# Per-batch 64×64 blocks for the score and mixing matmuls of the layer-0 expert attention on the tensor engine

A Trainium2 kernel in raw Bass, reviewed for correctness before it was run.

## The reference

~~~python
import numpy as np
import jax
import jax.numpy as jnp
def _softmax(x, axis=-1):
    return jax.nn.softmax(x, axis=axis)
def _gelu(x):
    return jax.nn.gelu(x, approximate=True)
def _silu(x):
    return jax.nn.silu(x)
def _sigmoid(x):
    return jax.nn.sigmoid(x)
def _layernorm(x, axis=-1, eps=1e-05):
    m = jnp.mean(x, axis=axis, keepdims=True)
    v = jnp.var(x, axis=axis, keepdims=True)
    return (x - m) / jnp.sqrt(v + eps)
def _scatter_add(tgt, idx, src, axis=0):
    return tgt.at[idx].add(src)
def _segment_sum(src, seg, n):
    return jax.ops.segment_sum(src, seg, n)
kernel_name = 'mk_flamingo_gated_d2_seqx_r8_ba2725'
def setup_inputs(seed: int=0):
    np.random.seed(seed)
    _w = jnp.asarray
    def _rec_inputs():
        import jax
        import jax.numpy as jnp
        _rk = jax.random.key(seed)
        x = 7.22e-05 + 1 * jax.random.normal(jax.random.fold_in(_rk, 1), (4, 512, 128), jnp.float32)
        _lenS = 512 - jax.random.randint(jax.random.fold_in(_rk, 7), (4,), 0, max(1, 512 // 4) + 1, jnp.int32)
        _lenS2 = 32 - jax.random.randint(jax.random.fold_in(_rk, 8), (4,), 0, max(1, 32 // 4) + 1, jnp.int32)
        _ctx_1024P = jax.random.normal(jax.random.fold_in(_rk, 11), (4, 16, 128), jnp.float32)
        _ctx_1024c = jax.random.dirichlet(jax.random.fold_in(_rk, 511), 0.3 * jnp.ones((16,), jnp.float32), (4, 32))
        _ctx_1024t = jnp.einsum('bsk,bkd->bsd', _ctx_1024c, _ctx_1024P)
        _ctx_1024t = _ctx_1024t * jax.lax.rsqrt(jnp.mean(jnp.square(_ctx_1024t)) + 1e-12) * 0.953939
        ctx_1024 = 4.13588e-05 + 0.999923 * (_ctx_1024t + 0.3 * jax.random.normal(jax.random.fold_in(_rk, 611), (4, 32, 128), jnp.float32))
        _validS = jnp.arange(512)[None, :] < _lenS[:, None]
        _validS2 = jnp.arange(32)[None, :] < _lenS2[:, None]
        _causal = jnp.tril(jnp.ones((512, 512), dtype=bool))
        mask_SxS2_bk0 = jnp.logical_not(jnp.broadcast_to(_validS2[0:1, :], (512, 32)))
        _g = jax.random.normal(jax.random.fold_in(_rk, 9001), (2, 2), jnp.float32)
        _g = jnp.sign(_g) * jnp.maximum(jnp.abs(_g), 1.0) + (_g == 0) * 1.0
        g_xattn = _g[0]
        g_ffn = _g[1]
        return (x, ctx_1024, mask_SxS2_bk0, g_xattn, g_ffn)
    x, ctx_1024, mask_SxS2_bk0, g_xattn, g_ffn = _rec_inputs()
    def _L0_xattn_setup():
        import jax, jax.numpy as jnp
        import numpy as np
        EMBED_DIM = 128
        B, QL, KL = (4, 256, 256)
        key = jax.random.key(seed)
        k1, k2, k3, k4 = jax.random.split(key, 4)
        hidden_states = jax.random.normal(k1, (B, QL, EMBED_DIM), dtype=jnp.float32)
        decoder_hidden_states = jax.random.normal(k2, (B, KL, EMBED_DIM), dtype=jnp.float32)
        Wq = jax.random.normal(k3, (EMBED_DIM, EMBED_DIM), dtype=jnp.float32) * (1.0 / np.sqrt(EMBED_DIM))
        Wkv = jax.random.normal(k4, (EMBED_DIM, 2 * EMBED_DIM), dtype=jnp.float32) * (1.0 / np.sqrt(EMBED_DIM))
        return {'hidden_states': hidden_states, 'decoder_hidden_states': decoder_hidden_states, 'Wq': Wq, 'Wkv': Wkv}
    _L0_xattn_all = _L0_xattn_setup()
    _L0_xattn_in = {k: v for k, v in _L0_xattn_all.items() if k in ('Wq', 'Wkv')}
    del _L0_xattn_all
    def _L0_ffn_setup():
        import math
        import jax, jax.numpy as jnp
        import numpy as np
        E = 8
        H = 128
        HP = 128
        SPARSITY = 8
        N_ROTATE = 64
        ROPE_BASE = 10000.0
        def _rope(x, pos):
            half = N_ROTATE // 2
            inv_freq = 1.0 / ROPE_BASE ** (jnp.arange(half, dtype=jnp.float32) * 2.0 / N_ROTATE)
            ang = pos.astype(jnp.float32)[..., None] * inv_freq
            sin, cos = (jnp.sin(ang), jnp.cos(ang))
            x1, x2 = (x[..., :half], x[..., half:])
            return jnp.concatenate([x1 * cos - x2 * sin, x2 * cos + x1 * sin], axis=-1)
        key = jax.random.key(seed)
        k1, k2, k3, k4 = jax.random.split(key, 4)
        B, T = (4, 1024)
        X = jax.random.normal(k1, (B, T, H), dtype=jnp.float32)
        Wr = jax.random.uniform(k2, (E, H), minval=-1 / math.sqrt(H), maxval=1 / math.sqrt(H), dtype=jnp.float32)
        bq = 1 / math.sqrt(3 * HP)
        Wqkv = jax.random.uniform(k3, (E, H, 3 * HP), minval=-bq, maxval=bq, dtype=jnp.float32)
        bo = 1 / math.sqrt(H * E)
        Wo = jax.random.uniform(k4, (E, HP, H), minval=-bo, maxval=bo, dtype=jnp.float32)
        return {'X': X, 'Wr': Wr, 'Wqkv': Wqkv, 'Wo': Wo}
    _L0_ffn_all = _L0_ffn_setup()
    _L0_ffn_in = {k: v for k, v in _L0_ffn_all.items() if k in ('Wr', 'Wqkv', 'Wo')}
    del _L0_ffn_all
    def _L1_xattn_setup():
        import jax, jax.numpy as jnp
        import numpy as np
        B, S, DIM, H = (4, 256, 128, 16)
        HD = DIM // H
        SCALE = HD ** (-0.5)
        def _heads(x):
            b, s, _ = x.shape
            return x.reshape(b, s, H, HD).transpose(0, 2, 1, 3)
        key = jax.random.key(seed)
        ks = jax.random.split(key, 7)
        init = 0.02
        return {'query': jax.random.normal(ks[0], (B, S, DIM), dtype=jnp.float32), 'key': jax.random.normal(ks[1], (B, S, DIM), dtype=jnp.float32), 'value': jax.random.normal(ks[2], (B, S, DIM), dtype=jnp.float32), 'attn_mask': jnp.tril(jnp.ones((S, S), dtype=bool)), 'Wq': jax.random.normal(ks[3], (DIM, DIM), dtype=jnp.float32) * init, 'Wk': jax.random.normal(ks[4], (DIM, DIM), dtype=jnp.float32) * init, 'Wv': jax.random.normal(ks[5], (DIM, DIM), dtype=jnp.float32) * init, 'Wo': jax.random.normal(ks[6], (DIM, DIM), dtype=jnp.float32) * init}
    _L1_xattn_all = _L1_xattn_setup()
    _L1_xattn_in = {k: v for k, v in _L1_xattn_all.items() if k in ('Wq', 'Wk', 'Wv', 'Wo')}
    del _L1_xattn_all
    def _L1_ffn_setup():
        import jax, jax.numpy as jnp
        import numpy as np
        LN_EPS = 1e-05
        def _swiglu(h, w_gate_up, w_down):
            gu = h @ w_gate_up.T
            gate, up = jnp.split(gu, 2, axis=-1)
            return jax.nn.silu(gate) * up @ w_down.T
        key = jax.random.key(seed)
        ks = jax.random.split(key, 6)
        d_model, d_ff, E = (128, 512, 8)
        shared_d_ff = d_ff // 4
        routed_d_ff = d_ff - shared_d_ff
        B, S = (4, 256)
        x = jax.random.normal(ks[0], (B, S, d_model), dtype=jnp.float32)
        ln_gamma = jnp.ones((d_model,), jnp.float32)
        ln_beta = jnp.zeros((d_model,), jnp.float32)
        router_w = jax.random.normal(ks[1], (E, d_model), jnp.float32) * 0.02
        gate_up_w = jax.random.normal(ks[2], (E, 2 * routed_d_ff, d_model), jnp.float32) * (1.0 / np.sqrt(d_model))
        down_w = jax.random.normal(ks[3], (E, d_model, routed_d_ff), jnp.float32) * (1.0 / np.sqrt(routed_d_ff))
        shared_gate_up_w = jax.random.normal(ks[4], (2 * shared_d_ff, d_model), jnp.float32) * (1.0 / np.sqrt(d_model))
        shared_down_w = jax.random.normal(ks[5], (d_model, shared_d_ff), jnp.float32) * (1.0 / np.sqrt(shared_d_ff))
        return dict(x=x, ln_gamma=ln_gamma, ln_beta=ln_beta, router_w=router_w, gate_up_w=gate_up_w, down_w=down_w, shared_gate_up_w=shared_gate_up_w, shared_down_w=shared_down_w)
    _L1_ffn_all = _L1_ffn_setup()
    _L1_ffn_in = {k: v for k, v in _L1_ffn_all.items() if k in ('ln_gamma', 'ln_beta', 'router_w', 'gate_up_w', 'down_w', 'shared_gate_up_w', 'shared_down_w')}
    del _L1_ffn_all
    return {'x': x, 'ctx_1024': ctx_1024, 'mask_SxS2_bk0': mask_SxS2_bk0, 'g_xattn': g_xattn, 'g_ffn': g_ffn, 'L0_xattn_Wq': _L0_xattn_in['Wq'], 'L0_xattn_Wkv': _L0_xattn_in['Wkv'], 'L0_ffn_Wr': _L0_ffn_in['Wr'], 'L0_ffn_Wqkv': _L0_ffn_in['Wqkv'], 'L0_ffn_Wo': _L0_ffn_in['Wo'], 'L1_xattn_Wq': _L1_xattn_in['Wq'], 'L1_xattn_Wk': _L1_xattn_in['Wk'], 'L1_xattn_Wv': _L1_xattn_in['Wv'], 'L1_xattn_Wo': _L1_xattn_in['Wo'], 'L1_ffn_ln_gamma': _L1_ffn_in['ln_gamma'], 'L1_ffn_ln_beta': _L1_ffn_in['ln_beta'], 'L1_ffn_router_w': _L1_ffn_in['router_w'], 'L1_ffn_gate_up_w': _L1_ffn_in['gate_up_w'], 'L1_ffn_down_w': _L1_ffn_in['down_w'], 'L1_ffn_shared_gate_up_w': _L1_ffn_in['shared_gate_up_w'], 'L1_ffn_shared_down_w': _L1_ffn_in['shared_down_w']}
def reference(x, ctx_1024, mask_SxS2_bk0, g_xattn, g_ffn, L0_xattn_Wq, L0_xattn_Wkv, L0_ffn_Wr, L0_ffn_Wqkv, L0_ffn_Wo, L1_xattn_Wq, L1_xattn_Wk, L1_xattn_Wv, L1_xattn_Wo, L1_ffn_ln_gamma, L1_ffn_ln_beta, L1_ffn_router_w, L1_ffn_gate_up_w, L1_ffn_down_w, L1_ffn_shared_gate_up_w, L1_ffn_shared_down_w):
    import jax
    import jax.numpy as jnp
    def _L0_xattn_ref(hidden_states, decoder_hidden_states, Wq, Wkv):
        import jax, jax.numpy as jnp
        import numpy as np
        EMBED_DIM = 128
        B, QL, KL = (4, 256, 256)
        d = Wq.shape[0]
        scale = 1.0 / np.sqrt(d)
        query = hidden_states @ Wq
        kv = decoder_hidden_states @ Wkv
        key, value = jnp.split(kv, 2, axis=-1)
        scores = jnp.einsum('bqd,bkd->bqk', query, key) * scale
        w = jax.nn.softmax(scores, axis=-1)
        return jnp.einsum('bqk,bkd->bqd', w, value)
    def _L0_ffn_ref(X, Wr, Wqkv, Wo):
        import math
        import jax, jax.numpy as jnp
        import numpy as np
        E = 8
        H = 128
        HP = 128
        SPARSITY = 8
        N_ROTATE = 64
        ROPE_BASE = 10000.0
        def _rope(x, pos):
            half = N_ROTATE // 2
            inv_freq = 1.0 / ROPE_BASE ** (jnp.arange(half, dtype=jnp.float32) * 2.0 / N_ROTATE)
            ang = pos.astype(jnp.float32)[..., None] * inv_freq
            sin, cos = (jnp.sin(ang), jnp.cos(ang))
            x1, x2 = (x[..., :half], x[..., half:])
            return jnp.concatenate([x1 * cos - x2 * sin, x2 * cos + x1 * sin], axis=-1)
        B, T, _ = X.shape
        k = min(max(T // SPARSITY, 2), T)
        logits = jax.nn.sigmoid(jnp.einsum('bth,eh->bte', X, Wr))
        topk_vals, topk_I = jax.lax.top_k(logits.transpose(0, 2, 1), k)
        idx_flat = topk_I.reshape(B, E * k)
        Xg = jnp.take_along_axis(X, idx_flat[:, :, None], axis=1).reshape(B, E, k, H)
        QKV = jnp.einsum('beki,eij->bekj', Xg, Wqkv)
        Q, K, V = jnp.split(QKV, 3, axis=-1)
        Q = jnp.concatenate([_rope(Q[..., :N_ROTATE], topk_I), Q[..., N_ROTATE:]], axis=-1)
        K = jnp.concatenate([_rope(K[..., :N_ROTATE], topk_I), K[..., N_ROTATE:]], axis=-1)
        M = topk_I[..., :, None] >= topk_I[..., None, :]
        scores = jnp.einsum('bekd,bemd->bekm', Q, K) / math.sqrt(HP)
        scores = jnp.where(M, scores, -jnp.inf)
        A = jax.nn.softmax(scores, axis=-1)
        AV = jnp.einsum('bekm,bemd->bekd', A, V)
        AV = AV * topk_vals[..., None]
        Xpre = jnp.einsum('bekj,eji->beki', AV, Wo)
        out = jnp.zeros((B, T, H), dtype=X.dtype)
        out = out.at[jnp.arange(B)[:, None], idx_flat].add(Xpre.reshape(B, E * k, H))
        return out
    def _L1_xattn_ref(query, key, value, attn_mask, Wq, Wk, Wv, Wo):
        import jax, jax.numpy as jnp
        import numpy as np
        B, S, DIM, H = (4, 256, 128, 16)
        HD = DIM // H
        SCALE = HD ** (-0.5)
        def _heads(x):
            b, s, _ = x.shape
            return x.reshape(b, s, H, HD).transpose(0, 2, 1, 3)
        q = _heads(query @ Wq.T)
        k = _heads(key @ Wk.T)
        v = _heads(value @ Wv.T)
        logits = jnp.einsum('bhqd,bhkd->bhqk', q, k) * SCALE
        mask = attn_mask[None, None, :, :]
        masked = jnp.where(mask, logits, -1000000000.0)
        weights = jax.nn.softmax(masked, axis=-1)
        weights = weights * mask.astype(weights.dtype)
        denom = jnp.maximum(weights.sum(axis=-1, keepdims=True), 1e-09)
        weights = weights / denom
        out = jnp.einsum('bhqk,bhkd->bhqd', weights, v)
        out = out.transpose(0, 2, 1, 3).reshape(query.shape[0], query.shape[1], -1)
        return out @ Wo.T
    def _L1_ffn_ref(x, ln_gamma, ln_beta, router_w, gate_up_w, down_w, shared_gate_up_w, shared_down_w):
        import jax, jax.numpy as jnp
        import numpy as np
        LN_EPS = 1e-05
        def _swiglu(h, w_gate_up, w_down):
            gu = h @ w_gate_up.T
            gate, up = jnp.split(gu, 2, axis=-1)
            return jax.nn.silu(gate) * up @ w_down.T
        B, S, D = x.shape
        E = router_w.shape[0]
        top_k = 2
        xt = x.reshape(-1, D)
        mu = jnp.mean(xt, axis=-1, keepdims=True)
        var = jnp.mean(jnp.square(xt - mu), axis=-1, keepdims=True)
        normed = (xt - mu) * jax.lax.rsqrt(var + LN_EPS) * ln_gamma + ln_beta
        logits = normed.astype(jnp.float32) @ router_w.T
        probs = jax.nn.softmax(logits, axis=-1)
        top_v, top_i = jax.lax.top_k(probs, top_k)
        gates = jax.nn.softmax(top_v, axis=-1)
        comb = jnp.sum(jax.nn.one_hot(top_i, E, dtype=gates.dtype) * gates[..., None], axis=1)
        out = jnp.zeros_like(normed)
        for e in range(E):
            y = _swiglu(normed, gate_up_w[e], down_w[e])
            out = out + comb[:, e, None] * y
        out = out + _swiglu(normed, shared_gate_up_w, shared_down_w)
        return out.reshape(B, S, D)
    x = x + jnp.tanh(g_xattn[0]) * _L0_xattn_ref(_layernorm(x, axis=-1), ctx_1024, L0_xattn_Wq, L0_xattn_Wkv)
    x = x + jnp.tanh(g_ffn[0]) * _L0_ffn_ref(_layernorm(x, axis=-1), L0_ffn_Wr, L0_ffn_Wqkv, L0_ffn_Wo)
    x = x + jnp.tanh(g_xattn[1]) * _L1_xattn_ref(_layernorm(x, axis=-1), ctx_1024, ctx_1024, mask_SxS2_bk0, L1_xattn_Wq, L1_xattn_Wk, L1_xattn_Wv, L1_xattn_Wo)
    x = x + jnp.tanh(g_ffn[1]) * _L1_ffn_ref(_layernorm(x, axis=-1), L1_ffn_ln_gamma, L1_ffn_ln_beta, L1_ffn_router_w, L1_ffn_gate_up_w, L1_ffn_down_w, L1_ffn_shared_gate_up_w, L1_ffn_shared_down_w)
    return x
_drawn_inputs = setup_inputs
def setup_inputs(seed=0):
    import zlib
    import numpy as np
    out = dict(_drawn_inputs(seed))
    spreads = {'g_ffn': (-1.0, 0.2), 'L1_ffn_ln_gamma': (1.0, 0.2), 'L1_ffn_ln_beta': (0.0, 0.1)}
    factors = {}
    for name, (base, spread) in spreads.items():
        noise = np.random.default_rng([zlib.crc32(name.encode()), seed]).standard_normal(out[name].shape)
        drawn = base * np.exp(spread * noise) if base else spread * noise
        out[name] = jnp.asarray(drawn.astype(out[name].dtype))
    for name, factor in factors.items():
        out[name] = (out[name] * factor).astype(out[name].dtype)
    return out
~~~

## The kernel before

This version passed the check below.

Parts that the change does not touch are left out, as marked.

~~~python
from contextlib import ExitStack
import numpy as np
import concourse.bass as bass
from concourse import mybir
F32 = mybir.dt.float32
F16 = mybir.dt.float16
BF16 = mybir.dt.bfloat16
I32 = mybir.dt.int32
U32 = mybir.dt.uint32
ALU = mybir.AluOpType
ACT = mybir.ActivationFunctionType
AX = mybir.AxisListType
ds = bass.ds
P = 128
B, S, D = 4, 512, 128
T = S // P
NT = B * T
KC = 32
E = 8
J = S // E
H = 16
HD = D // H
HC = P // KC
NC = H // HC
NROT = 64
FF = 384
FC = FF // P
NF = 2 * FC
WS = 256.0
TP = 2 * P
REG = B * S + TP
TILES = (2 * B * S + E * (TP - 1)) // TP
ROUNDS = -(-TILES // 4)
TTAB = 4 * ROUNDS + 8
PAY_W = D + 3
LN_EPS = 1e-5
TOPV = -3.0e38
NQ = 2 * D + D + 1
W_QK = 0
W_GU = W_QK + E * 2 * D
W_DN = W_GU + E * 2 * FF
W_SG = W_DN + E * FC * D
W_SD = W_SG + 2 * D
W_END = W_SD + D
CH = 512
CHUNKS = -(-W_END // CH)
SH = 2
EARLY = 12
AT_ONCE = 3
WLOAD = 4
WRING = 3 * WLOAD
NX = E * B // 2
TAB_BANK = (2, 6, 5, 7)
A_EVERY = 3
A_PE = {"xt": 6, "scores": 8, "et": 10, "mix": 12, "xt2": 21, "logits": 22}
A_ACT = {"norm": 2, "xt_out": 3, "exp": 6, "et_out": 7, "norm2": 15, "xt2_out": 18, "high": 61}
A_DVE = {"stats": -23, "shift": 13, "sum": 13, "add": 18, "logits_out": 41}
A_POOL = {"rstd": -44, "rstd2": 11, "low": 28}
X_EVERY = 3
X_PE = {"project": 0, "turn": 6, "scores": 6.5, "et": 11, "mix": 14}
X_ACT = {"rows": 2, "turn_out": 4.5, "exp": 6, "et_out": 10.5, "high": 15}
X_DVE = {"rotate": 0, "max": 6, "scale": 7, "low": 16}
C_EVERY = 1
C_PE = {"first_key": -5.25, "scatter": -5.2, "keys": -5.1, "xt": 0.5, "scores": 1.6, "et": 3, "pv": 4, "ot": 5.5, "w": 6, "turn": 9.1,
        "logits": 10.5, "rank": 11.4}
C_ACT = {"early_chunk": -4.9, "keys_out": -4.8, "last_key_out": -1.95, "first_norm": -1.9, "chunk": -1.15, "norm": 1.1, "xt_out": 1.8, "exp": 3.2, "e1t": 4.5, "ont": 6.5, "norm2": 8,
         "high": 8.6, "turn_out": 10.8, "exp_logits": 11.4}
C_DVE = {"residual": -4.8, "shift": 1.9, "over_sum": 4.4, "add": 6.3, "affine": 7.6, "low": 8.9,
         "shift_logits": 10.4, "route": 10.9, "slots": 12}
C_POOL = {"rstd": -4.6, "early_low": -5.3, "low": -0.9, "rstd2": 6.5, "send": 12.5, "send2": 16.1}
C_FIRST = 3
C_ID, C_HM, C_HR, C_S, C_STP, C_EREG, C_I8, C_P8, C_2T = 0, 128, 144, 160, 208, 256, 264, 272, 280
C_END = C_2T + NT
G_ID, G_IOTA, G_TRIG, G_COMB, G_TRI, G_ONE = 0, 128, 192, 704, 832, 960
G_END = 1088
def skewed(n, every, at):
    return [(stage, i) for _, i, stage in sorted((every * i + slot, i, stage) for stage, slot in at.items() for i in range(n))]
def build(nc, x_in, ctx_in, mask_in, gx_in, gf_in, wq0_in, wkv0_in, wr0_in, wv0_in, wo0_in, wk1_in,
          wq1_in, wv1_in, wo1_in, gamma_in, beta_in, router_in, wbig_in, c32_in, c16_in, cbf_in,
          pad_in, out):
    disp = nc.dram_tensor("dispatched_rows", ((E + 1) * REG, PAY_W), F32).ap()
    ytok = nc.dram_tensor("expert_rows", (2 * B * S, D), F32).ap()
# ... lines 83 to 85 left out
    with ExitStack() as ctx:
        def sb(name, shape, dt=F32):
            return ctx.enter_context(nc.sbuf_tensor(name, shape, dt))
        def sem(name):
            return ctx.enter_context(nc.semaphore(name))
        psum = ctx.enter_context(nc.psum_tensor("bank", [P, 8 * 512], F32))
# ... lines 92 to 115 left out
        qk = region_w[:, 0:8 * D].rearrange("p (q h d) -> p q h d", q=4, h=2)
        qkt = region_w[:, E * D:E * D + 8 * P].rearrange("p (q n) -> p q n", q=4)
        wk1 = sb("wk1", [P, D])
        wq1 = sb("wq1", [P, D])
# ... lines 120 to 156 left out
        selt = sb("chosen_t", [P, P], F16)
        esl, etl = (region_k[:, i, :].rearrange("p (q n) -> p q n", q=4) for i in (1, 2))
        vv = xh
        rpa = region_k[:, 0, 0:4 * D].rearrange("p (q h d) -> p q h d", q=4, h=2)
        top8 = sb("top8", [B * E, 8])
# ... lines 162 to 225 left out
        HB = 2 * FF
# ... lines 227 to 297 left out
        qk_turned_out = sem("qk_turned_out")
        slot_scores = sem("slot_scores")
        slot_max = sem("slot_max")
        slot_exp = sem("slot_exp")
# ... lines 302 to 440 left out
        def _(act):
# ... lines 442 to 456 left out
            def split_high(i):
                if i % WLOAD == 0:
                    act.wait_ge(w_loaded[i // WLOAD], 16)
                n = min(CH, W_END - i * CH)
                r = slice(i % WRING * CH, i % WRING * CH + n)
                act.activation(wf[:, r], wf[:, r], ACT.Copy, scale=WS).then_inc(a_link, 1)
                act.wait_ge(a_link, i + 1)
# ... lines 464 to 515 left out
            for stage, n in skewed(NX, X_EVERY, X_ACT):
                q = n % 4
                if stage == "rows":
# ... lines 519 to 521 left out
                    act.activation(qk[:, q, :, NROT:D], bank[n % 2][:, D:2 * D].rearrange("p (h d) -> p h d", h=2),
                                   ACT.Copy, scale=1.0 / WS)
                    act.activation(vv[:, q, :], bank[n % 2][:, 2 * D:3 * D], ACT.Copy, scale=1.0 / WS)
                    act.activation(lsl[:, q:q + 1], bank[n % 2][:, 3 * D:3 * D + 1], ACT.Exp, scale=-1.0 / WS).then_inc(rows_out, 1)
                elif stage == "turn_out":
                    act.wait_ge(qk_turned, n + 1)
                    wait(act, slot_scores, n - 3)
                    act.activation(qkt[:, q, :], bank[2 + n % 2][:, 0:2 * P], ACT.Copy, scale=D ** -0.25).then_inc(qk_turned_out, 1)
                elif stage == "exp":
                    act.wait_ge(slot_max, n + 1)
# ... lines 532 to 534 left out
                elif stage == "et_out":
                    act.wait_ge(slot_exp_turned, n + 1)
                    wait(act, slot_mixed, n - 3)
                    act.activation(etl[:, q, :], bank[4 + n % 2][:, P:2 * P], ACT.Copy).then_inc(slot_exp_out, 1)
                elif stage == "high" and q == 3:
                    g = n // 4
# ... lines 541 to 622 left out
        def _(pool):
# ... lines 624 to 632 left out
            def rstd_of(b, ready, done):
                n = slice(b * T, (b + 1) * T)
                pool.wait_ge(ready, b + 1)
                pool.tensor_scalar(nmr[:, n], mv[:, n, 0], -1.0, 0.0, ALU.mult, ALU.add)
# ... lines 637 to 639 left out
            def split_low(i):
                pool.wait_ge(w_high_done, i + 1)
                n = min(CH, W_END - i * CH)
                r = slice(i % WRING * CH, i % WRING * CH + n)
                c = slice(i * CH, i * CH + n)
                pool.tensor_tensor(wl[:, c], wf[:, r], wh[:, c], ALU.subtract).then_inc(w_low_done, 1)
            for stage, b in skewed(B, A_EVERY, A_POOL):
                n = slice(b * T, (b + 1) * T)
                if stage == "rstd":
                    rstd_of(b, pre0_stats, pre0_rstd)
# ... lines 650 to 700 left out
            for n in range(TILES):
                pool.wait_ge(dest_ready, n + 1)
                pool.wait_ge(rows_ready, n + 1)
                for h in range(2):
                    pool.indirect_dma_start(ytok, bass.IndirectOffsetOnAxis(dst[:, n, h:h + 1].bitcast(U32), 0),
                                            yv[n % 4][:, h * D:(h + 1) * D], None,
                                            bounds_check=2 * B * S - 1, oob_is_err=False).then_inc(rows_sent[n % 4], 16)
            pool.wait_ge(sh_added, B)
            n = slice((B - 1) * T, NT)
            for c in range(2):
                pool.wait_ge(last_gated, c + 1)
# ... lines 712 to 715 left out
        def _(dve):
# ... lines 717 to 731 left out
            for stage, b in skewed(B, A_EVERY, A_DVE):
# ... lines 733 to 735 left out
                elif stage == "shift":
                    s3 = bank[2][:, 0:T * KC].rearrange("p (t k) -> p t k", k=KC)
                    dve.wait_ge(cross0_scores, b + 1)
                    link(dve.tensor_reduce(nm[:, b, :], s3, AX.X, ALU.max, negate=True))
                    dve.tensor_tensor(es[:, b, :, :], s3, bc(nm[:, b, :], KC), ALU.add).then_inc(cross0_shifted, 1)
                elif stage == "sum":
# ... lines 742 to 786 left out
            for stage, n in skewed(NX, X_EVERY, X_DVE):
# ... lines 788 to 801 left out
                elif stage == "max":
                    dve.wait_ge(slot_scores, n + 1)
                    wait(dve, slot_exp, n - 3)
                    dve.tensor_reduce(nms[:, q:q + 1], bank[4 + n % 2][:, 0:P], AX.X, ALU.max, negate=True).then_inc(slot_max, 1)
                elif stage == "scale":
                    dve.wait_ge(slot_exp, n + 1)
# ... lines 808 to 827 left out
            for stage, t in skewed(NT, C_EVERY, C_DVE):
                b = t // T
                n = slice(b * T, (b + 1) * T)
                if stage == "residual" and t % T == 0:
                    dve.wait_ge(scattered, b + 1)
# ... lines 833 to 835 left out
                elif stage == "shift":
                    s3 = bank[1][:, :].rearrange("p (h k) -> p h k", k=KC)
                    dve.wait_ge(cross1_scores, t + 1)
                    link(dve.tensor_reduce(nm1[:, t % 2, :], s3, AX.X, ALU.max, negate=True))
                    wait(dve, cross1_exp_turned, t - 1)
                    dve.tensor_tensor(e1[:, t % 2, :].rearrange("p (h k) -> p h k", k=KC), s3, bc(nm1[:, t % 2, :], KC),
# ... lines 842 to 872 left out
                elif stage == "shift_logits" and t % T == T - 1:
                    l3 = bank[6][:, 0:T * E].rearrange("p (t e) -> p t e", e=E)
                    dve.wait_ge(route_logits, b + 1)
                    link(dve.tensor_reduce(rmax[:, :], l3, AX.X, ALU.max, negate=True))
                    dve.tensor_tensor(prob[:, n, :], l3, bc(rmax[:, :], E), ALU.add).then_inc(route_shifted, 1)
                elif stage == "route" and t % T == T - 1:
# ... lines 879 to 953 left out
                dve.wait_ge(rows_loaded[n % 4], n // 4 * 16 + 16)
                dve.scalar_tensor_tensor(dst[:, n, :], xd[:, n % 4, :, D + 1], te[:, n:n + 1], xd[:, n % 4, :, D],
                                         ALU.is_equal, ALU.add).then_inc(dest_ready, 1)
            slot_dest(0)
            slot_dest(1)
            for s in range(TILES + 2):
                v = s % 2
                if s < TILES:
                    dve.wait_ge(silu_done, s + 1)
                    dve.wait_ge(up_made, s + 1)
                    wait(dve, hidden_low, s - 1)
                    dve.scalar_tensor_tensor(hid[:, v, :], gu_ps[v][:, HB:2 * HB], 1.0 / WS, sil[:, v, :],
                                             ALU.mult, ALU.mult).then_inc(hidden_done, 1)
                if s + 2 < TILES:
                    slot_dest(s + 2)
                if 0 <= s - 2:
                    n = s - 2
                    dve.wait_ge(down_made, n + 1)
                    wait(dve, rows_sent[n % 4], n // 4 * 32)
                    dve.tensor_scalar(yv[n % 4], bank[7][:, 0:TP], 1.0 / WS, None, ALU.mult).then_inc(rows_ready, 1)
                if s < TILES:
                    dve.wait_ge(hidden_high, s + 1)
                    dve.tensor_tensor(hsplit[:, v, HB:2 * HB], hid[:, v, :], hsplit[:, v, 0:HB],
                                      ALU.subtract).then_inc(hidden_low, 1)
            dve.wait_ge(top2_exp, 1)
            link(dve.tensor_scalar(gden[:, :], gexp[:, :], 1.0, None, ALU.add))
            link(dve.reciprocal(gden[:, :], gden[:, :]))
            dve.tensor_scalar(gate[:, :, 0], gden[:, :], tg[:, 3:4], None, ALU.mult)
            dve.scalar_tensor_tensor(gate[:, :, 1], gexp[:, :], tg[:, 3:4], gden[:, :], ALU.mult, ALU.mult).then_inc(gates_done, 1)
            dve.wait_ge(gates_done, 1)
            shared_dve(SH, B)
            for b in range(B - 1):
                dve.wait_ge(x_loaded[b], 32)
                for c in range(2):
                    for t in range(b * T, (b + 1) * T):
                        last = dve.scalar_tensor_tensor(x[:, t, :], yk[:, t, c * D:(c + 1) * D], gate[:, t, c:c + 1],
                                                        x[:, t, :], ALU.mult, ALU.add)
                    if c == 0:
                        link(last)
                last.then_inc(sum_done, 1)
        @block.tensor
        def _(pe):
            def mm(o, l, r, start=True, stop=True):
                return pe.matmul(o, l, r, start=start, stop=stop)
            pe.wait_ge(ctx_loaded, 48)
            ctxt = ctxr[:, :, 0, :]
            mm(bank[7][:, 0:B * KC], wkv0[:, 0:D], ctxt).then_inc(k0_made, 1)
            for b in range(B):
                mm(bank[6][0:KC, b * D:(b + 1) * D], ctxr[:, b, 0, :], wkv0[:, D:2 * D])
            pe.wait_ge(k0_out, 1)
            mm(bank[7][:, P:P + B * KC], wq0[:, :], k0t[:, :]).then_inc(wqk0_made, 1)
            for stage, b in skewed(B, A_EVERY, A_PE):
                n0 = b * T
                if stage == "xt":
                    pe.wait_ge(pre0_normed, b + 1)
                    pe.wait_ge(c32_loaded, 16)
                    if b >= 2:
                        pe.wait_ge(pre0_turned_out, b - 1)
                    for t in range(T):
                        last = pe.transpose(bank[b % 2][:, t * P:(t + 1) * P], xh[:, n0 + t, :], ident)
                    last.then_inc(pre0_turned, 1)
                elif stage == "scores":
                    pe.wait_ge(pre0_turned_out, b + 1)
                    pe.wait_ge(wqk0_out, 1)
                    if b >= 1:
                        pe.wait_ge(cross0_shifted, b)
                    for t in range(T):
                        last = mm(bank[2][:, t * KC:(t + 1) * KC], xt[:, b, t * P:(t + 1) * P], wk0[:, b, :])
                    last.then_inc(cross0_scores, 1)
                elif stage == "et":
                    pe.wait_ge(cross0_exp, b + 1)
                    if b >= 1:
                        pe.wait_ge(cross0_exp_out, b)
                    for t in range(T):
                        last = pe.transpose(bank[3][0:KC, t * P:(t + 1) * P], es[:, b, t, :], ident)
                    last.then_inc(cross0_exp_turned, 1)
                elif stage == "mix":
                    pe.wait_ge(cross0_exp_out, b + 1)
                    pe.wait_ge(v0_out, 1)
                    if b >= 2:
                        pe.wait_ge(sel_stats, b - 1)
                    for t in range(T):
                        last = mm(bank[4 + b % 2][:, t * D:(t + 1) * D], et0[:, b, t * P:(t + 1) * P], v0[:, b, :])
                    last.then_inc(cross0_mixed, 1)
                elif stage == "xt2":
                    pe.wait_ge(sel_normed, b + 1)
                    pe.wait_ge(pre0_turned_out, min(b + 3, B))
                    if b >= 2:
                        pe.wait_ge(sel_turned_out, b - 1)
                    for t in range(T):
                        last = pe.transpose(bank[b % 2][:, t * P:(t + 1) * P], xh[:, n0 + t, :], ident)
                    last.then_inc(sel_turned, 1)
                elif stage == "logits":
                    pe.wait_ge(sel_turned_out, b + 1)
                    pe.wait_ge(gates_loaded, 48)
                    if b >= 1:
                        pe.wait_ge(sel_logits_out, b)
                    for t in range(T):
                        last = mm(bank[6][:, t * E:(t + 1) * E], xt[:, b, t * P:(t + 1) * P], wr0[:, :])
                    last.then_inc(sel_logits, 1)
            pe.wait_ge(sel_logits_out, B)
            for t in range(T):
                last = pe.transpose(bank[0][0:B * E, t * P:(t + 1) * P], lg[:, t, :, :].rearrange("p b e -> p (b e)"), ident)
            last.then_inc(logit_rows, 1)
            pe.wait_ge(vo0_loaded, 32)
            for e in range(E):
                last = mm(bank[4 + e // 4][:, (e % 4) * D:(e % 4 + 1) * D], wv0[:, e, :], wo0[:, e, :])
                if e % 4 == 3:
                    last.then_inc(vwo_made, 1)
            pe.wait_ge(layer1_loaded, 128)
            mm(bank[2][:, 0:B * KC], wk1[:, :], ctxt)
            for b in range(B):
                last = mm(bank[3][:, b * D:(b + 1) * D], ctxr[:, b, :, :].rearrange("p r k -> p (r k)"), wv1[:, :])
            last.then_inc(kv1_made, 1)
            pe.wait_ge(slot_rows_made, 1)
            for t in range(T):
                last = pe.transpose(bank[1][:, t * B * E:(t + 1) * B * E], sel[:, t * P:(t + 1) * P], ident[0:B * E, 0:B * E])
            last.then_inc(slot_rows_turned, 1)
            pe.wait_ge(c16_loaded, 32)
            pe.wait_ge(chosen_out, 1)
            tri, one = c16[:, G_TRI:G_TRI + P], c16[:, G_ONE:G_ONE + P]
            for t in range(T):
                o = bank[1][:, P + t * B * E:P + (t + 1) * B * E]
                last = mm(o, tri, selt[:, t * B * E:(t + 1) * B * E], True, t == 0)
                for u in range(t):
                    last = mm(o, one, selt[:, u * B * E:(u + 1) * B * E], False, u == t - 1)
            last.then_inc(slots_counted, 1)
            pe.wait_ge(sel_low, B)
            pe.wait_ge(vwo_scaled, 3)
            pe.wait_ge(v1_out, 1)
            for b in range(B):
                g = 3 * (b % 2)
                for t in range(T):
                    n = b * T + t
                    pe.wait_ge(one_hot_made, n + 1)
                    if t == 0 and b >= 2:
                        pe.wait_ge(gathered_out, 2 * (b - 1))
                        pe.wait_ge(trig_out, b - 1)
                    for h, lhs in ((0, xs[:, 0, n, :]), (1, xs[:, 1, n, :]), (2, c16[:, G_TRIG + t * D:G_TRIG + (t + 1) * D])):
                        last = mm(bank[g + h][:, :], lhs, pick[:, n, :], start=t == 0, stop=t == T - 1)
                    if t == T - 1:
                        last.then_inc(gathered, 1)
                    if n >= 2:
                        pe.wait_ge(one_hot_turned_out, n - 1)
                    for p in range(E // 2):
                        last = mm(bank[6 + t % 2][:, p * P:(p + 1) * P], pick[:, n, p * P:(p + 1) * P], ident16)
                    last.then_inc(one_hot_turned, 1)
            pe.wait_ge(trig_out, B)
            pe.wait_ge(gathered_out, 2 * (B - 1))
            pe.wait_ge(one_hot_turned_out, NT)
            for q in range(4):
                for u in range(4):
                    e, h = 2 * q + u // 2, u % 2
                    last = mm(bank[TAB_BANK[q]][:, u * P:(u + 1) * P], trg[:, e, 2 * h:2 * h + 2, :].rearrange("p b j -> p (b j)"),
                              c16[:, G_COMB:G_COMB + P])
                last.then_inc(tables_made, 1)
            pe.wait_ge(gathered_out, 2 * B)
            pe.wait_ge(w_low_done, 4)
            pe.wait_ge(vwo_split, 1)
            for stage, n in skewed(NX, X_EVERY, X_PE):
                q, e, h = n % 4, n // 2, n % 2
                if stage == "project":
                    wait(pe, rows_out, n - 1)
                    xa, xb = (xg[:, i, e, 2 * h:2 * h + 2, :].rearrange("p b j -> p (b j)") for i in range(2))
                    c = slice(W_QK + 2 * D * e, W_QK + 2 * D * (e + 1))
                    for c0, w, wa, wb in ((0, 2 * D, wh[:, c], wl[:, c]), (2 * D, D + 1, vwh[:, e, :], vwl[:, e, :])):
                        o = bank[n % 2][:, c0:c0 + w]
                        mm(o, xa, wa, True, False)
                        mm(o, xa, wb, False, False)
                        last = mm(o, xb, wa, False, True)
                    last.then_inc(qkv_made, 1)
                elif stage == "turn":
                    pe.wait_ge(tables_out, 2)
                    pe.wait_ge(tables_out_late, 2)
                    pe.wait_ge(rope_done, n + 1)
                    pe.wait_ge(rows_out, n + 1)
                    wait(pe, qk_turned_out, n - 1)
                    for i in range(2):
                        last = pe.transpose(bank[2 + n % 2][:, i * P:(i + 1) * P], qk[:, q, i, :], ident)
                    last.then_inc(qk_turned, 1)
                elif stage == "scores":
                    pe.wait_ge(qk_turned_out, n + 1)
                    wait(pe, slot_exp_out, n - 1)
                    o = bank[4 + n % 2][:, 0:P]
                    mm(o, identbf, causal, True, False)
                    mm(o, qkt[:, q, 0:P], qkt[:, q, P:2 * P], False, True).then_inc(slot_scores, 1)
                elif stage == "et":
                    pe.wait_ge(slot_scaled, n + 1)
                    pe.transpose(bank[4 + n % 2][:, P:2 * P], esl[:, q, :], ident).then_inc(slot_exp_turned, 1)
                elif stage == "mix":
                    g = n // 4
                    pe.wait_ge(slot_exp_out, n + 1)
                    if q == 0:
                        wait(pe, mixed_low, g - 1)
                    for i in range(2):
                        b = 2 * h + i
                        last = mm(bank[6 + g % 2][J * (e % 2):J * (e % 2 + 1), b * D:(b + 1) * D],
                                  etl[:, q, i * J:(i + 1) * J], vv[:, q, :])
                    last.then_inc(slot_mixed, 1)
            pe.wait_ge(mask_done, 1)
            pe.wait_ge(v_blocks_done, B)
            for stage, t in skewed(NT, C_EVERY, C_PE):
                b = t // T
                if stage == "scatter" and t % T == 0:
                    pe.wait_ge(mixed_low, E // 2)
                    wait(pe, pre1_stats, b - 1)
                    for u in range(T):
                        o = bank[6 + b % 2][:, u * D:(u + 1) * D]
                        for g in range(E // 2):
                            mm(o, pickt[:, t + u, g, :], yh[:, g, b, :], g == 0, False)
                            last = mm(o, pickt[:, t + u, g, :], yl[:, g, b, :], False, g == E // 2 - 1)
                    last.then_inc(scattered, 1)
                elif stage in ("first_key", "keys") and t == 0:
                    pe.wait_ge(qk_turned_out, NX)
                    pe.wait_ge(slot_exp_out, NX)
                    for c in range(1) if stage == "first_key" else range(1, B):
                        pe.wait_ge(k_blocks_done, c + 1)
                        mm(bank[2 + c][:, :], wq1[:, :], kbl[:, c, :]).then_inc(wqk1_made, 1)
                elif stage == "w":
                    pe.wait_ge(cross1_turned_out, t + 1)
                    wait(pe, cross1_added, t)
                    mm(bank[5][:, 0:D], ont[:, t % 2, :], wo1[:, :]).then_inc(cross1_projected, 1)
                elif stage == "ot":
                    pe.wait_ge(cross1_over_sum, t + 1)
                    wait(pe, cross1_turned_out, t)
                    pe.transpose(bank[4][:, 0:P], on[:, t % 2, :], ident).then_inc(cross1_turned, 1)
                elif stage == "pv":
                    pe.wait_ge(cross1_exp_out, t + 1)
                    wait(pe, cross1_over_sum, t)
                    for c in range(NC):
                        n = HC * (HD + 1)
                        last = mm(bank[3][:, c * n:(c + 1) * n], e1t[:, t % 2, c * P:(c + 1) * P],
                                  vblk[:, t // T, c * HC:(c + 1) * HC, :].rearrange("p h d -> p (h d)"))
                    last.then_inc(cross1_mixed, 1)
                elif stage == "et":
                    pe.wait_ge(cross1_exp, t + 1)
                    wait(pe, cross1_exp_out, t)
                    for c in range(NC):
                        last = pe.transpose(bank[2][:, c * P:(c + 1) * P], e1[:, t % 2, c * P:(c + 1) * P], ident)
                    last.then_inc(cross1_exp_turned, 1)
                elif stage == "scores":
                    pe.wait_ge(pre1_turned_out, t + 1)
                    pe.wait_ge(wqk1_out, B)
                    wait(pe, cross1_shifted, t)
                    mm(bank[1][:, :], identbf, maskbf[:, t % T:t % T + 1, :].to_broadcast((P, H, KC)), True, False)
                    mm(bank[1][:, :], xtc[:, t % 2, :], a1[:, t // T, :], False, True).then_inc(cross1_scores, 1)
                elif stage == "xt":
                    pe.wait_ge(pre1_normed, t + 1)
                    wait(pe, pre1_turned_out, t)
                    pe.transpose(bank[0][:, 0:P], xh[:, t, :], ident).then_inc(pre1_turned, 1)
                elif stage == "turn" and t % T == T - 1:
                    wait(pe, slots_ready, b)
                    wait(pe, routed_marked, b)
                    pe.wait_ge(pre1_stats, B)
                    for h, s in ((0, ffn_high), (1, ffn_low)):
                        pe.wait_ge(s, b + 1)
                        for u in range(T):
                            w = pay[:, b * T + u, h * (D // 2):(h + 1) * (D // 2)].bitcast(F16)
                            last = mm(bank[6 + h][:, u * P:(u + 1) * P], w, ident16)
                        last.then_inc(ffn_turned, 1)
                elif stage == "logits" and t % T == T - 1:
                    pe.wait_ge(ffn_turned_out, 2 * b + 2)
                    pe.wait_ge(router_split, 1)
                    for u in range(T):
                        c = slice(b * S + u * P, b * S + (u + 1) * P)
                        o = bank[6][:, u * E:(u + 1) * E]
                        mm(o, ntt[:, 0, c], router16[:, 0, :], True, False)
                        mm(o, ntt[:, 0, c], router16[:, 1, :], False, False)
                        last = mm(o, ntt[:, 1, c], router16[:, 0, :], False, True)
                    last.then_inc(route_logits, 1)
                elif stage == "rank" and t % T == T - 1:
                    pe.wait_ge(routed_marked, b + 1)
                    for u in range(T):
                        o = bank[7][:, u * E:(u + 1) * E]
                        mm(o, tri, msel[:, b * T + u, :], True, False)
                        for v in range(u):
                            mm(o, one, msel[:, b * T + v, :], False, False)
                        last = mm(o, one, base[:, b, :], False, True)
                    last.then_inc(route_ranks, 1)
                    if b == B - 1:
                        mm(bank[6][:, 0:E], one, base[:, B, :]).then_inc(counts_made, 1)
            def shared_pe(b0, b1):
                for b in range(b0, b1 + 1):
                    if b < b1:
                        wait(pe, sh_hidden, b - 1)
                        for c in range(2):
                            w = slice(W_SG + c * D, W_SG + (c + 1) * D)
                            o, n = bank[2 * (b % 2) + c][:, :], slice(b * S, (b + 1) * S)
                            mm(o, wh[:, w], ntt[:, 0, n], True, False)
                            mm(o, wh[:, w], ntt[:, 1, n], False, False)
                            mm(o, wl[:, w], ntt[:, 0, n], False, True).then_inc(sh_gate_up, 1)
                    if b > b0:
                        c = b - 1
                        pe.wait_ge(sh_low, b)
                        wait(pe, sh_added, c - 1)
                        for t in range(T):
                            o = bank[4 + c % 2][:, t * D:(t + 1) * D]
                            hi = hsp[:, c % 2, t * P:(t + 1) * P]
                            lo = hsp[:, c % 2, S + t * P:S + (t + 1) * P]
                            mm(o, hi, wh[:, W_SD:W_SD + D], True, False)
                            mm(o, hi, wl[:, W_SD:W_SD + D], False, False)
                            last = mm(o, lo, wh[:, W_SD:W_SD + D], False, True)
                        last.then_inc(sh_down, 1)
            pe.wait_ge(w_low_done, CHUNKS)
            shared_pe(0, SH)
            window = pe.alloc_register("window")
            def load_window(i):
                pe.reg_load(window, te_i[0:1, ds(i, 1)])
            def experts():
                word = pe.snap(window, min_val=0, max_val=8 ** 8 - 1)
                return [(word >> (3 * j)) & (E - 1) for j in range(8)]
            gu_w = [w[:, W_GU:W_DN].rearrange("p (e n) -> p e n", e=E) for w in (wh, wl)]
            dn_w = [w[:, W_DN:W_SG].rearrange("p (e n) -> p e n", e=E) for w in (wh, wl)]
            def turn(n):
                pe.wait_ge(rows_loaded[n % 4], n // 4 * 16 + 16)
                wait(pe, rows_turned_out, n)
                for k in range(2):
                    for h in range(2):
                        w = xd[:, n % 4, h, k * (D // 2):(k + 1) * (D // 2)].bitcast(F16)
                        last = pe.transpose(xt_ps[:, k * TP + h * P:k * TP + (h + 1) * P], w, ident16)
                last.then_inc(rows_turned, 1)
            def gate_up(n, expert):
                w = [[v[:, ds(expert, 1), i * P:(i + 1) * P].rearrange("p e n -> p (e n)") for v in gu_w] for i in range(NF)]
                pe.wait_ge(rows_turned_out, n + 1)
                wait(pe, hidden_done, n - 1)
                xa, xb = xdt[:, n % 2, 0:TP], xdt[:, n % 2, TP:2 * TP]
                for i in range(NF):
                    o = gu_ps[n % 2][:, i * TP:(i + 1) * TP]
                    mm(o, w[i][0], xa, True, False)
                    mm(o, w[i][0], xb, False, False)
                    last = mm(o, w[i][1], xa, False, True)
                    if i == FC:
                        last.then_inc(gate_made, 1)
                last.then_inc(up_made, 1)
            def down(n, expert):
                w = [[v[:, ds(expert, 1), i * D:(i + 1) * D].rearrange("p e n -> p (e n)") for v in dn_w] for i in range(FC)]
                pe.wait_ge(hidden_low, n + 1)
                wait(pe, rows_ready, n)
                for h in range(2):
                    o = bank[7][:, h * D:(h + 1) * D]
                    for i in range(FC):
                        hi = hsplit[:, n % 2, i * TP + h * P:i * TP + (h + 1) * P]
                        lo = hsplit[:, n % 2, HB + i * TP + h * P:HB + i * TP + (h + 1) * P]
                        mm(o, hi, w[i][0], i == 0, False)
                        mm(o, hi, w[i][1], False, False)
                        last = mm(o, lo, w[i][0], False, i == FC - 1)
                last.then_inc(down_made, 1)
            pe.wait_ge(tiles, 3)
            load_window(0)
            e = experts()
            load_window(1)
            turn(0)
            pe.wait_ge(sh_added, SH)
            gate_up(0, e[0])
            turn(1)
            for s in range(TILES):
                u = s % 4
                if s and u == 0:
                    before, e = e, experts()
                    if s // 4 + 1 < ROUNDS:
                        load_window(s // 4 + 1)
                if s + 2 < TILES:
                    turn(s + 2)
                if s + 1 < TILES:
                    gate_up(s + 1, e[u + 1])
                if s > 0:
                    down(s - 1, e[u - 1] if u else before[3])
            down(TILES - 1, e[(TILES - 1) % 4])
            pe.wait_ge(hidden_done, TILES)
            shared_pe(SH, B)
def constants():
    p = np.arange(P)
    c32 = np.zeros((P, C_END), np.float32)
    c32[:, C_ID:C_ID + P] = np.eye(P)
    c32[:, C_HM:C_HM + H] = p[:, None] // HD == np.arange(H)
    c32[:, C_HR:C_HR + H] = p[:, None] // KC == np.arange(H) % HC
    c32[:, C_S:C_S + TTAB] = np.arange(TTAB)
    c32[:, C_STP:C_STP + TTAB] = TP * np.arange(TTAB)
    c32[:, C_EREG:C_EREG + E] = REG * np.arange(E)
    c32[:, C_I8:C_I8 + E] = np.arange(E)
    c32[:, C_2T:C_2T + NT] = 2 * (p[:, None] + P * np.arange(NT))
    c32[:, C_P8:C_P8 + 8] = 8.0 ** np.arange(8)
    half = NROT // 2
# ... lines 1337 to 1382 left out
def kernel(**inputs):
    import concourse.bacc as bacc
    from concourse.bass_utils import run_bass_kernel_spmd
    nc = bacc.Bacc("TRN2", target_bir_lowering=False, num_devices=1)
    arrays, args = {}, []
    for n, v in enumerate(laid_out(inputs)):
        v = np.ascontiguousarray(v)
        arrays[f"in{n}"] = v
        args.append(nc.dram_tensor(f"in{n}", v.shape, mybir.dt.from_np(v.dtype), kind="ExternalInput").ap())
    args.append(nc.dram_tensor("out", (B, S, D), F32, kind="ExternalOutput").ap())
# ... lines 1393 to 1395 left out
~~~

## The change

Each trip of the layer-0 expert attention handles 128 slots, which are two batches of 64. Only the two diagonal 64×64 blocks of the score matrix matter, because the additive mask already removes the cross-batch blocks. The change computes just those blocks on top of the mask, and contracts each batch's weights only with its own 64 value rows. The smaller matmuls fall on separate 64-wide tiles of the PE array and can overlap, while all semaphore counts stay as they were.

~~~diff
--- before.py
+++ after.py
@@ -1135,9 +1135,12 @@
                     pe.wait_ge(qk_turned_out, n + 1)
                     wait(pe, slot_exp_out, n - 1)
                     o = bank[4 + n % 2][:, 0:P]
                     mm(o, identbf, causal, True, False)
-                    mm(o, qkt[:, q, 0:P], qkt[:, q, P:2 * P], False, True).then_inc(slot_scores, 1)
+                    for i in range(2):
+                        r = slice(i * J, (i + 1) * J)
+                        last = mm(o[r, r], qkt[:, q, r], qkt[:, q, P + i * J:P + (i + 1) * J], False, True)
+                    last.then_inc(slot_scores, 1)
                 elif stage == "et":
                     pe.wait_ge(slot_scaled, n + 1)
                     pe.transpose(bank[4 + n % 2][:, P:2 * P], esl[:, q, :], ident).then_inc(slot_exp_turned, 1)
                 elif stage == "mix":
@@ -1146,10 +1149,10 @@
                     if q == 0:
                         wait(pe, mixed_low, g - 1)
                     for i in range(2):
                         b = 2 * h + i
-                        last = mm(bank[6 + g % 2][J * (e % 2):J * (e % 2 + 1), b * D:(b + 1) * D],
-                                  etl[:, q, i * J:(i + 1) * J], vv[:, q, :])
+                        r = slice(i * J, (i + 1) * J)
+                        last = mm(bank[6 + g % 2][J * (e % 2):J * (e % 2 + 1), b * D:(b + 1) * D], etl[r, q, r], vv[r, q, :])
                     last.then_inc(slot_mixed, 1)
             pe.wait_ge(mask_done, 1)
             pe.wait_ge(v_blocks_done, B)
             for stage, t in skewed(NT, C_EVERY, C_PE):
~~~

## The check

The check is the build for the chip, then a run in the instruction-level simulator with its race detector on. The run must end, and the outputs must be finite and agree with the reference within bounds. The ways it can end:

A. it passes
B. a data race: two accesses to the same memory (SBUF, PSUM or DRAM) that nothing orders, a PSUM bank conflict among them
C. a semaphore race: a wait that different increments can meet, or an increment or clear that is not ordered with a wait and can change what the wait sees
D. deadlock or hang: instructions wait on each other for ever, whether the build finds the cycle, the simulator stops, or the run times out
E. NaN or inf turns up in an output or on the way
F. wrong values: finite, but they differ from the reference by more than the check allows
G. a read of memory that was never written or still holds another tile's data, or an access out of bounds
H. the build refuses the kernel: no space, an operand or instruction that the hardware rules do not allow, or a check of the builder such as low-precision accumulation
I. the chip stops the program with an error

## The review, before the run

**Mixing stage: two row tiles, one bank (least trusted).** The old matmuls contracted over all 128 partitions. The new operands are `etl[r, q, r]` and `vv[r, q, :]` with `r = slice(i * J, (i + 1) * J)` and J = 64. So i = 0 runs on array rows 0–63 and i = 1 on rows 64–127.

Both write `bank[6 + g % 2][J * (e % 2):J * (e % 2 + 1), b * D:(b + 1) * D]`. At n = 0 that is bank 6, partitions 0–63, columns 0–127, then bank 6, partitions 0–63, columns 128–255. Bank and quadrants are the same; only the columns differ.

Nothing stands between the two. They are consecutive trips of `for i in range(2)`, with no wait between and one `last.then_inc(slot_mixed, 1)` after both.

The Trainium skill's page "PSUM — Partial Sum Buffer" says different row tiles may not access one PSUM bank at the same time. Software must order them, and two such writes of one tiling mode into one bank and quadrant raise a collision at four or more fp32 columns. Here each write has 128 columns. Disjoint columns do not help, because the conflict is counted per bank and quadrant.

The skill's page "TensorE: Matmul & The Clock Gate" says matmuls on different row groups start a few nanoseconds apart. In-order issue therefore does not separate these writes. The pattern occurs in all NX = 16 trips.

The visible old code gives no evidence that this is tolerated. Its K = 32 matmuls, such as those on `et0` and `sel`, contract from full tiles that appear to start at partition 0. The open question is whether the race detector models two row tiles of one engine or treats PE program order as enough.

**Score stage: column tiles.** `o[r, r]` keeps K = 128 and splits the output into partitions 0–63 and 64–127. These are different column tiles and different quadrants of one bank, which is allowed. Matmuls complete in program order, so the increment on the second covers the first.

**Written bits.** `mm(o, identbf, causal, True, False)` covers all 128×128 elements and sets their bits. Both block matmuls use start False, so they add onto the mask. The off-diagonal blocks hold the mask alone, so the DVE maximum over `[:, 0:P]` reads no unwritten bytes. Those blocks never receive a stop=True matmul. Stop has no effect on the chip, but a strict group check in the simulator could object.

**Values.** Scores are query rows by key columns. `qkt[:, q, r]` and `qkt[:, q, P + i * J:P + (i + 1) * J]` pick the same batch on both sides. After the transpose, `etl` has keys on partitions and queries on columns, so `etl[r, q, r]` with `vv[r, q, :]` is the right block. The old full contraction was correct only if cross-batch weights were already zero, so dropping those terms changes nothing material. The mask without a score added stays strongly negative.

**Semaphores.** `slot_scores` and `slot_mixed` still rise once per n, 16 times each. The waits `slot_scores, n + 1`, `slot_exp_out, n + 1` and `mixed_low, g - 1` are unchanged. No new cycle or ambiguous wait appears.

**Reuse of buffers.** Banks 4 and 5 are still guarded by `wait(pe, slot_exp_out, n - 1)`, and banks 6 and 7 by `mixed_low`. The reads of `etl` and `vv` are subsets of the old ones, under the same `slot_exp_out` wait.

**Legality.** Start partitions 0 and 64 are legal tile positions. Both mixing operands start at the same partition. Output at partition 64 was already used by the old mixing stage. Shapes match: K = 64, M = 64, N = 128 for mixing; K = 128, M = 64, N = 64 for scores. The reuse of `r`, `i` and `last` does no harm.

The only hazard left open by the code is the pair of mixing matmuls. Separate banks for the two row halves, or a wait on the first before the second, would close it.

A 0.38, B 0.49, C 0.01, D 0.01, E 0.01, F 0.03, G 0.02, H 0.04, I 0.01

Forecast: B.

## The result

The version failed with a data race.

~~~text
PsumBankConflict: PSUM bank conflict (core 0): PE WRITE(bank) and the earlier PE WRITE(bank) both use PSUM bank 6, partitions 0-31, and nothing orders them: the earlier instruction is PE instruction #308 and engine PE is only synchronized with PE instructions through #298. PSUM collision: two Tensor Engine matmuls from different row tiles (stationary operands at SBUF partitions 0 and 64, tiling mode 64x64) write the same PSUM bank quadrant (partitions 0-63 and 0-63) without ordering. The PE array runs different row tiles of one tiling mode concurrently; on trn2 this is NRT error 1004 (PSUM_COLLISION) at 4 or more fp32 columns per matmul and silently wrong sums at 1-2 columns. Order the two with a semaphore wait, or put them on different banks. (neuron-cc's scheduler fences such pairs, in a pass concourse does not run; Tile serializes the accesses to each PSUM bank.)
Prior Instruction I-3838 :  PE Matmult wait:S[slot_exp_out]>=1 out=[dt.float32@bank_set+3072:[[4096, 64], [1, 128]]] in=[dt.float32@x_hat_set:[[2048, 64], [1, 128]], dt.float32@region_k_set+1024:[[2048, 64], [1, 64]]] start_tensor_calc=True stop_tensor_calc=True tile_size=(64, 64) tile_position=(0, 0) 
Current Instruction I-3839 :  PE Matmult out=[dt.float32@bank_set+3200:[[4096, 64], [1, 128]]] in=[dt.float32@x_hat_set+131072:[[2048, 64], [1, 128]], dt.float32@region_k_set+132160:[[2048, 64], [1, 64]]] start_tensor_calc=True stop_tensor_calc=True tile_size=(64, 64) tile_position=(64, 0)  update:S[slot_mixed]++1
~~~

## The repair

A later version passed the same check. Against the failing version:

~~~diff
--- before.py
+++ after.py
@@ -1090,19 +1090,25 @@
                         pe.wait_ge(gathered_out, 2 * (b - 1))
                         pe.wait_ge(trig_out, b - 1)
                     for h, lhs in ((0, xs[:, 0, n, :]), (1, xs[:, 1, n, :]), (2, c16[:, G_TRIG + t * D:G_TRIG + (t + 1) * D])):
                         last = mm(bank[g + h][:, :], lhs, pick[:, n, :], start=t == 0, stop=t == T - 1)
                     if t == T - 1:
                         last.then_inc(gathered, 1)
                     if n >= 2:
                         pe.wait_ge(one_hot_turned_out, n - 1)
                     for p in range(E // 2):
-                        last = mm(bank[6 + t % 2][:, p * P:(p + 1) * P], pick[:, n, p * P:(p + 1) * P], ident16)
+                        o = bank[6 + t % 2][:, p * P:(p + 1) * P]
+                        if b % 2 == 0:
+                            last = mm(o, pick[:, n, p * P:(p + 1) * P], ident16)
+                        else:
+                            for i in range(2):
+                                c = p * P + (1 - i) * J
+                                last = mm(o[i * J:(i + 1) * J, :], pick[:, n, c:c + J], ident16)
                     last.then_inc(one_hot_turned, 1)
             pe.wait_ge(trig_out, B)
             pe.wait_ge(gathered_out, 2 * (B - 1))
             pe.wait_ge(one_hot_turned_out, NT)
             for q in range(4):
                 for u in range(4):
                     e, h = 2 * q + u // 2, u % 2
                     last = mm(bank[TAB_BANK[q]][:, u * P:(u + 1) * P], trg[:, e, 2 * h:2 * h + 2, :].rearrange("p b j -> p (b j)"),
                               c16[:, G_COMB:G_COMB + P])
@@ -1142,22 +1148,24 @@
                     last.then_inc(slot_scores, 1)
                 elif stage == "et":
                     pe.wait_ge(slot_scaled, n + 1)
                     pe.transpose(bank[4 + n % 2][:, P:2 * P], esl[:, q, :], ident).then_inc(slot_exp_turned, 1)
                 elif stage == "mix":
                     g = n // 4
                     pe.wait_ge(slot_exp_out, n + 1)
                     if q == 0:
                         wait(pe, mixed_low, g - 1)
+                    elif q == 2:
+                        pe.wait_ge(slot_mixed, n)
                     for i in range(2):
                         b = 2 * h + i
-                        r = slice(i * J, (i + 1) * J)
-                        last = mm(bank[6 + g % 2][J * (e % 2):J * (e % 2 + 1), b * D:(b + 1) * D], etl[r, q, r], vv[r, q, :])
+                        r, c = slice(i * J, (i + 1) * J), (e + i) % 2 * J
+                        last = mm(bank[6 + g % 2][c:c + J, b * D:(b + 1) * D], etl[r, q, r], vv[r, q, :])
                     last.then_inc(slot_mixed, 1)
             pe.wait_ge(mask_done, 1)
             pe.wait_ge(v_blocks_done, B)
             for stage, t in skewed(NT, C_EVERY, C_PE):
                 b = t // T
                 if stage == "scatter" and t % T == 0:
                     pe.wait_ge(mixed_low, E // 2)
                     wait(pe, pre1_stats, b - 1)
                     for u in range(T):
~~~

## Which parts matter

Each of these was run through the same check:

- only the part of the repair at lines 1099 to 1099 (from `last = mm(bank[6 + t % 2][:, p * P:(p + 1) * P], pick[:, n, p * P:(p +`) of the failing version: failed with a data race, as before
- only the part of the repair at lines 1151 to 1154 (from `for i in range(2):`) of the failing version: gave wrong values ("output 0 (4, 512, 128): relative error 2.938e-02 (under 2e-2 is asked for); farthest at (1, 315, 26): -0.8200935125350952 for 0.9304459095001221")

## Why

**The fault.** It lies in the two new lines of the "mix" stage, `r = slice(i * J, (i + 1) * J)` and the matmul that reads `etl[r, q, r]` and `vv[r, q, :]`. With J = 64, i = 0 contracts partitions 0–63 and i = 1 contracts partitions 64–127. These are two row tiles of the PE array. The output rows `J * (e % 2):J * (e % 2 + 1)` do not depend on i, so both tiles write the same partitions of the same bank. The only increment follows the second matmul.

**The reported pair.** The first matmul waits on `slot_exp_out>=1`, so this is trip n = 0, with e = 0, h = 0 and g = 0. The outputs start at 3072 and 3200. Since 3072 = 6 × 512, they are bank 6, columns 0–127 and 128–255, both on partitions 0–63. The columns are disjoint, but the tool counts bank and quadrant. The tile positions are (0, 0) and (64, 0).

**Why PE order did not count.** In the old version both matmuls contracted all 128 partitions, so there were no separate row tiles. After the change only a wait or an explicit drain could order the pair, and none lies between two consecutive matmuls.

The "through #298" in the message fits the code. Before mix 0, PE issues turn 2 (two transposes), project 4 (six matmuls) and scores 2 (three). Scores 2 waits for `qk_turned_out`, which follows the second transpose of turn 2. If only matmuls and transposes are numbered, that transpose is #298, because 298 + 6 + 3 + 1 = 308. The numbering rule is inferred.

**What removes the race.** The cure is `c = (e + i) % 2 * J`, used as `c:c + J` in the output. Within one trip the two row tiles now write opposite partition halves, hence different quadrants of the bank. By the tool's rule, which counts bank and quadrant, the conflict is gone. With the mix part alone (lines 1151 to 1154) the check went past the race and failed on values.

**Why the other part is needed.** For odd b (i = 1), the even expert of each pair now sits on partitions 64–127 and the odd one on 0–63. The scatter contracts `pickt[:, t + u, g, :]` with `yh[:, g, b, :]` and `yl` over those partitions, so the one-hot rows must be swapped too. The `else` branch does this with `c = p * P + (1 - i) * J` when b is odd. Without it the relative error was 2.938e-02, farthest at batch 1, which is odd. With that part alone the race remained. It has no bearing on the race but is required by the cure.

**The added wait.** `pe.wait_ge(slot_mixed, n)` at q == 2 covers the step from an even to an odd expert, where each half of the bank changes row tile. It looks redundant. Mix n−1 and et n both sort at 3n + 11, and the smaller trip index puts mix n−1 first. Mix n already waits for `slot_exp_out` at n + 1, which follows et n. Leaving the wait out was not run; the runs of parts appear to keep it with the mix lines.

**The other half of the change.** The split score matmuls stay as they were in the version that passed, so they are not at fault.

**Not settled.** Whether a wait between the two mixing matmuls of the failing version, or separate banks for them, would pass was not run. The tool text names both as remedies.

## On a chip

The fault should be expected to do harm on a chip too. The Trainium skill's page "PSUM — Partial Sum Buffer" reports error 1004, measured, when two row tiles of one tiling mode write one bank and quadrant with four or more fp32 columns per matmul, and each write here has 128. The tool message says the same for trn2; no chip run of this kernel is shown. The same page quotes AWS's tiling guide as barring different row tiles from one bank at the same time, with no exception for quadrants, so the repair's placement is shown clean by the check and not by a chip run.

## The review in hindsight

The forecast was right, and so was the place. The deciding step was to turn the slices into tile positions: rows 0–63 and 64–127 feeding "bank 6, partitions 0–63" with only the columns differing. The review then refused both disjoint columns and in-order issue as excuses on the chip. It left open whether the race detector would treat PE program order as enough; for this pair it did not. It also cleared the score stage by showing that its two outputs are column tiles on different quadrants, and the passing version keeps that code.

The remedies it named are the two that the tool names. The review offered "Separate banks for the two row halves, or a wait on the first before the second". Where the conflict is counted per bank and quadrant, a third way is open: send the two row tiles to opposite partition halves of the same bank. The review's other statement, that different row tiles may not access one bank at the same time, would not allow it. The repair takes that way, and it keeps the two matmuls free to overlap.

## What to carry to other kernels

When a contraction is cut into slices of partitions, write down for each matmul its row tile and the bank and quadrants of its output. Where two row tiles of one tiling mode write one bank and quadrant, look for a wait or an explicit drain between them; disjoint columns and PE program order do not suffice. Different quadrants of one bank passed this check, but no chip run shows that placement clean, and the vendor's rule is stated for the whole bank. If the cure moves results to other partitions, follow every later contraction over those partitions and permute its other operand the same way: here the race-free half of the repair alone gave wrong values.
